# A change to a kernel

A Trainium2 kernel in raw Bass. Each change is traced through the code before it is run; then its result is given, and at the end why.

## The inputs

From the reference program:

~~~python
kernel_name = 'mk_perceiver_d2_seqx_r4_04de15'
~~~

The reference program's inputs, by name, type and shape:

~~~text
x: float32 [1, 256, 512]
ctx_2048: float32 [1, 4096, 512]
L0_xattn_ln_w: float32 [512]
L0_xattn_ln_b: float32 [512]
L0_xattn_wq: float32 [2048, 512]
L0_xattn_wq_scale: float32 []
L0_xattn_q_in_scale: float32 [512]
L0_xattn_wqx: float32 [2048, 512]
L0_xattn_wqx_scale: float32 []
L0_xattn_qx_in_scale: float32 [512]
L0_xattn_wk: float32 [1024, 512]
L0_xattn_wk_scale: float32 []
L0_xattn_k_in_scale: float32 [512]
L0_xattn_wv: float32 [1024, 512]
L0_xattn_wv_scale: float32 []
L0_xattn_v_in_scale: float32 [512]
L0_xattn_w_kv_x: float32 [2048, 512]
L0_xattn_qln_w: float32 [128]
L0_xattn_qln_b: float32 [128]
L0_xattn_kln_w: float32 [128]
L0_xattn_kln_b: float32 [128]
L0_xattn_qxln_w: float32 [128]
L0_xattn_qxln_b: float32 [128]
L0_xattn_kxln_w: float32 [128]
L0_xattn_kxln_b: float32 [128]
L0_xattn_wproj: float32 [512, 4096]
L0_xattn_proj_w_scale: float32 []
L0_xattn_proj_in_scale: float32 []
L0_xattn_proj_smooth: float32 [4096]
L0_attn_W_Q: float32 [16, 128, 512]
L0_attn_W_K: float32 [16, 128, 512]
L0_attn_W_V: float32 [16, 128, 512]
L0_attn_W_O: float32 [16, 512, 128]
L0_ffn_gate_w: float32 [2048, 512]
L0_ffn_up_w: float32 [2048, 512]
L0_ffn_down_w: float32 [512, 2048]
L1_xattn_Wq: float32 [512, 512]
L1_xattn_bq: float32 [512]
L1_xattn_Wkv: float32 [512, 1024]
L1_xattn_bkv: float32 [1024]
L1_xattn_Wp: float32 [512, 512]
L1_xattn_bp: float32 [512]
L1_attn_wq: float32 [2048, 512]
L1_attn_wk: float32 [512, 512]
L1_attn_wv: float32 [512, 512]
L1_attn_wo: float32 [512, 2048]
L1_ffn_gate_w: float32 [32, 512]
L1_ffn_w_gate_up: float32 [32, 512, 704]
L1_ffn_w_down: float32 [32, 352, 512]
L1_ffn_ws_gate_up: float32 [512, 1408]
L1_ffn_ws_down: float32 [704, 512]
~~~

## The kernel

This version passes the check below. Parts that the changes do not touch are left out, as marked.

~~~python
from contextlib import ExitStack
import concourse.bass as bass
import numpy as np
from concourse import mybir
F32 = mybir.dt.float32
BF16 = mybir.dt.bfloat16
U8 = mybir.dt.uint8
U16 = mybir.dt.uint16
U32 = mybir.dt.uint32
ALU = mybir.AluOpType
ACT = mybir.ActivationFunctionType
AX = mybir.AxisListType
P = 128
TOK = 256
NT = TOK // P
DM = 512
KC = DM // P
D = 128
SC = 4096
NCT = SC // P
NH = 16
NG = 8
EPS = 1e-5
# ... lines 24 to 27 left out
DECAY_HEADS_PER_GROUP = 4
# ... lines 29 to 35 left out
EG = 8
# ... lines 37 to 40 left out
class Stage:
# ... lines 42 to 44 left out
        self.memory = ExitStack()
        return self
    def sb(self, name, shape, dt=F32):
        return self.memory.enter_context(self.nc.sbuf_tensor(f"{self.name}_{name}", shape, dt))
    def ps(self, name, shape, dt=F32):
        return self.memory.enter_context(self.nc.psum_tensor(f"{self.name}_{name}", shape, dt))
    def sem(self, name):
        s = self.nc.alloc_semaphore(f"{self.name}_{name}")
        self.sems.append(s)
        return s
# ... lines 55 to 58 left out
class Chain:
    def __init__(self, eng, sem, base=0):
        self.eng, self.sem, self.base, self.n = eng, sem, base, 0
    def after(self, ins):
        self.n += 1
        ins.then_inc(self.sem, 1)
        self.eng.wait_ge(self.sem, self.base + self.n)
    def settle(self, ins):
        self.after(ins)
        self.n += 1
        self.eng.sem_inc(self.sem, 1)
def fp8_round(dve, link, y, power, shifted, out):
    link(dve.tensor_scalar(power.bitcast(U16), y.bitcast(U16), 0x7F80, None, ALU.bitwise_and))
# ... lines 72 to 125 stand in the diff
        q = [st.sb(f"q{e}", [P, 2, TOK]) for e in range(2)]
        k = [st.sb(f"k{e}", [P, TOK]) for e in range(2)]
        val = [st.sb(f"val{e}", [P, NT, D]) for e in range(2)]
        prob = [st.sb(f"prob{n}", [P, NT, TOK]) for n in range(4)]
        probT = [st.sb(f"probT{n}", [P, NT, TOK]) for n in range(4)]
        peak = st.sb("peak", [P, 4, NT])
# ... lines 132 to 135 left out
        scores = [st.ps(f"scores{n}", [P, NT, TOK]) for n in range(4)]
        tp = [st.ps(f"tp{u}", [P, NT, TOK]) for u in range(2)]
        out = [st.ps(f"out{e}", [P, 2, TOK]) for e in range(2)]
        names = "free staged scores shift exp norm turned probT out put dve"
        s_free, s_in, s_sc, s_sh, s_exp, s_norm, s_tp, s_pt, s_out, s_put, s_dve = (st.sem(n) for n in names.split())
        with nc.Block() as block:
            @block.gpsimd
            def _(pool):
                with pool.Fori(0, NG // 2) as i:
                    for e in range(2):
                        pool.wait_ge(s_out, i * 4 + (2 * e + 2))
                        pool.sem_inc(s_free, 1)
                        pool.wait_ge(s_free, i * 2 + (e + 1))
                        pool.tensor_copy(q[e][:, :, :], qT[:, bass.ds(i * 4 + 2 * e, 2), :]).then_inc(s_in, 1)
                        pool.tensor_copy(k[e][:, :], kT[:, bass.ds(i * 2 + e, 1), :].rearrange("p a n -> p (a n)")).then_inc(s_in, 1)
                        pool.tensor_copy(val[e][:, :, :], v[:, :, bass.ds(i * (2 * D) + e * D, D)]).then_inc(s_in, 1)
            @block.tensor
            def _(pe):
                pe.sem_inc(s_out, 4)
                pe.sem_inc(s_tp, 4)
                with pe.Fori(0, NG // 2) as i:
                    def weigh(n):
                        e, u = n // 2, n % 2
                        pe.wait_ge(s_pt, i * 4 + (n + 5))
                        if u == 0:
                            pe.wait_ge(s_put, i * 2 + (e + 1))
                        for kt in range(NT):
                            mm = pe.matmul(out[e][:, u, :], val[e][:, kt, :], probT[n][:, kt, :], start=(kt == 0), stop=(kt == 1))
                        mm.then_inc(s_out, 1)
# ... lines 165 to 225 left out
def wide_cross_attention_stage(nc, C, ctxT, s_ctx, w, s_w, wkv_dram, q_dram, vecs, inv_smooth, cat, units, early):
# ... lines 227 to 230 left out
    VR, SR = LAG + 1, LAG - 1
# ... lines 232 to 234 left out
    with Stage(nc, "wide") as st:
# ... lines 236 to 238 left out
        values = [st.sb(f"values{i}", [P, 4, D]) for i in range(VR)]
# ... lines 240 to 246 left out
        eps = st.sb("eps", [P, 1])
        stats = st.sb("stats", [P, 4, 6])
        mv = st.sb("mv", [P, 4, 2])
        std = st.sb("std", [P, 4])
        rstd = st.sb("rstd", [P, 4])
# ... lines 252 to 256 left out
        b = st.ps("turned", [P, 4, P])
# ... lines 258 to 266 left out
        with nc.Block() as block:
# ... lines 268 to 294 left out
            def _(pool):
# ... lines 296 to 298 left out
                for m in range(N):
# ... lines 300 to 305 left out
                    for j in range(lowest, 4):
# ... lines 307 to 309 left out
                        ins = pool.tensor_tensor(sums[0][:, :], before, part[:, j, :], ALU.add)
# ... lines 311 to 361 left out
                def turn(n):
                    pe.wait_ge(s_kn, n + 1)
                    if n >= 1:
                        pe.wait_ge(s_kt, n)
                    for j in range(4):
                        mm = pe.transpose(b[:, j, :], keys[n % 2][:, j, :], C["ident"][:, :])
                    mm.then_inc(s_t, 1)
# ... lines 369 to 427 left out
                def keep_values(m, h):
                    act.wait_ge(s_vp, 2 * (m - LATE) + h + 1)
                    if h == 0:
                        act.wait_ge(s_o, m - VR + 1)
                    act.copy(values[m % VR][:, 2 * h:2 * h + 2, :], a[h][:, :, D:]).then_inc(s_vk, 1)
# ... lines 433 to 572 left out
        lhs = st.sb("lhs", [P, 2 * NH, TOK], F32R)
        raw = [st.sb(f"raw{i}", [P, CH, DM]) for i in range(NRAW)]
        hi = [st.sb(f"hi{i}", [P, CH, DM], F32R) for i in range(NSPLIT)]
        lo = [st.sb(f"lo{i}", [P, CH, DM], F32R) for i in range(NSPLIT)]
        acc = [st.ps(f"acc{t}", [P, DM]) for t in range(NT)]
        s_raw = [st.sem(f"raw_loaded{i}") for i in range(NRAW)]
        s_q, s_mm, s_hi, s_lo, s_dve = (st.sem(n) for n in ("rounded", "products", "high", "low", "dve"))
        with nc.Block() as block:
            @block.sync
            def _(sp):
                for c in range(NCH):
                    if c >= NRAW:
                        sp.wait_ge(s_lo, c - NRAW + 1)
                    sp.dma_start(raw[c % NRAW][:, :, :], w_dram[c]).then_inc(s_raw[c % NRAW], 16)
            @block.scalar
            def _(act):
                for c in range(NCH // 2, NCH):
                    act.copy(lhs[:, CH * c:CH * (c + 1), :], cat[:, CH * c:CH * (c + 1), :]).then_inc(s_q, 1)
                for c in range(NCH):
                    act.wait_ge(s_raw[c % NRAW], 16 * (c // NRAW + 1))
                    if c >= NSPLIT:
                        act.wait_ge(s_mm, c - NSPLIT + 1)
                    act.copy(hi[c % NSPLIT][:, :, :], raw[c % NRAW][:, :, :]).then_inc(s_hi, 1)
# ... lines 596 to 645 left out
    wqkv, wo, deq, raw, s_w, s_wo, s_unit = loads
# ... lines 647 to 662 left out
        sc = [st.ps(f"scores{u}", [P, 3, P]) for u in range(2)]
        tp = st.ps("turned", [P, 4, P])
        op = st.ps("out", [P, 2, TOK])
        acc = [st.ps(f"acc{t}", [P, DM]) for t in range(NT)]
        names = "masks proj proj_copied scores masked shift exp inv norm turned kept probT out z acc dequantised dve"
        (s_mk, s_p, s_pc, s_sc, s_ms, s_sh, s_exp, s_inv, s_norm, s_tp, s_kept, s_pt, s_out, s_z, s_acc, s_deq, s_dve) = (
            st.sem(n) for n in names.split())
# ... lines 670 to 698 left out
            def _(pool):
                pool.memset(mask[:, :, :], 0.0).then_inc(s_mk, 1)
                pool.wait_ge(s_mk, 1)
                for b in (0, 2):
                    pool.affine_select(out=mask[:, b, :], in_=mask[:, b, :], compare_op=ALU.is_ge, fill=-1e9, base=0,
                                       pattern=[[-1, P]], channel_multiplier=1).then_inc(s_mk, 1)
# ... lines 705 to 896 left out
        xT = st.sb("xT", [P, KC, TOK])
# ... lines 898 to 905 left out
        tp = [st.ps(f"tp{e}", [P, DM]) for e in range(2)]
        acc = [st.ps(f"acc{t}", [P, DM]) for t in range(NT)]
        names = "dequantised turned copied gate_up exp used down dve"
        s_q, s_t, s_c, s_g, s_e, s_u, s_dn, s_dve = (st.sem(n) for n in names.split())
# ... lines 910 to 935 left out
                def keep(n):
                    act.wait_ge(s_t, n + 3)
                    act.copy(hT[:, n, :, :].rearrange("p a b -> p (a b)"), tp[n % 2][:, :]).then_inc(s_c, 1)
# ... lines 939 to 948 left out
                def turn(n):
                    pe.wait_ge(s_q, n + 1)
                    if n >= 2:
                        pe.wait_ge(s_c, n - 1)
                    for j in range(4):
                        mm = pe.transpose(tp[n % 2][:, j * P:(j + 1) * P], deq[n % 2][:, j * P:(j + 1) * P], C["ident"][:, :])
                    mm.then_inc(s_t, 1)
# ... lines 956 to 988 left out
            def sb(name, shape):
                return inner.enter_context(nc.sbuf_tensor(name, shape, F32))
# ... lines 991 to 998 left out
                def _(sp):
                    sp.dma_start(wqkv[0][:, :, :, :], A["wqkv0"][0]).then_inc(s_w[0], 16)
                    sp.dma_start(deq[0][:, :], early[0]).then_inc(s_unit[0], 16)
                    sp.dma_start(raw[0][:, :], A["ffn_units"][1]).then_inc(s_unit[1], 16)
                    sp.dma_start(deq[2][:, :], early[1]).then_inc(s_unit[2], 16)
                    sp.dma_start(wo[0][:, :, :], A["wo0"][0]).then_inc(s_wo[0], 16)
                    sp.dma_start(wqkv[1][:, :, :, :], A["wqkv0"][1]).then_inc(s_w[1], 16)
                    sp.dma_start(wo[1][:, :, :], A["wo0"][1]).then_inc(s_wo[1], 16)
            layernorm_stage(nc, "ln1", C, x, xT)
            causal_attention_stage(nc, C, xT, A, x, weights, early, (wqkv, wo, deq, raw, s_w, s_wo, s_unit))
        xn = memory.enter_context(nc.sbuf_tensor("xn2", [P, NT, DM], F32))
        xT = memory.enter_context(nc.sbuf_tensor("xT2", [P, KC, TOK], F32))
# ... lines 1011 to 1032 left out
        tp = [st.ps(f"tp{i}", [P, 4, TOK], BF16) for i in range(4)]
        s_mm, s_q, s_t, s_dve = (st.sem(n) for n in ("products", "rounded", "turned", "dve"))
# ... lines 1035 to 1086 left out
        values = st.sb("values", [P, NCT, P], BF16)
# ... lines 1088 to 1126 left out
        tiles = [(s[0], s[1], s[2] // 4) for s in order if s[0] == "key product" and s[2] % 4 == 0 or s[0] == "value product" and s[1] >= 1 and s[2] % 4 == 0
                 or s[0] == "finish"]
# ... lines 1129 to 1163 left out
                pool.tensor_copy(fold[:, :], C["ident"][:, 0:HD]).then_inc(s_fold, 1)
                for k in range(1, P // HD):
                    pool.wait_ge(s_fold, k)
                    pool.tensor_tensor(fold[:, :], fold[:, :], C["ident"][:, k * HD:(k + 1) * HD], ALU.add).then_inc(s_fold, 1)
# ... lines 1168 to 1315 left out
                def keep_values(c, j):
                    if j == 0:
                        act.wait_ge(s_wv, 32 * (c + 1))
                    if c >= 1:
                        act.wait_ge(s_vq, 4 * (c - 1) + j // 2 + 1)
                    act.wait_ge(s_vm, c * NS + j + 1)
                    src = a[j % 4] if c == 0 else vp
                    act.activation(vT[:, j * 512:(j + 1) * 512], src[:, :], ACT.Identity, bias=vbias[:, 0:1]).then_inc(s_vc, 1)
# ... lines 1324 to 1469 left out
def projection_stage(nc, name, zT, n_in, w_dram, bias_dram, x):
    with Stage(nc, name) as st:
        w = st.sb("w", [P, n_in, DM])
        bias = st.sb("bias", [P, DM])
        acc = [st.ps(f"acc{t}", [P, DM]) for t in range(NT)]
        s_in, s_mm, s_dve = (st.sem(n) for n in ("loaded", "products", "dve"))
        with nc.Block() as block:
            @block.sync
            def _(sp):
                sp.dma_start(w[:, :, :], w_dram).then_inc(s_in, 16)
                sp.dma_start(bias[:, :], bias_dram).then_inc(s_in, 16)
            @block.tensor
            def _(pe):
                pe.wait_ge(s_in, 32)
                for t in range(NT):
                    for j in range(n_in):
                        mm = pe.matmul(acc[t][:, :], zT[:, j, t * P:(t + 1) * P], w[:, j, :], start=(j == 0), stop=(j == n_in - 1))
                    mm.then_inc(s_mm, 1)
            @block.vector
            def _(dve):
                link = Chain(dve, s_dve).after
                dve.wait_ge(s_in, 32)
                for t in range(NT):
                    link(dve.tensor_tensor(x[:, t, :], x[:, t, :], bias[:, :], ALU.add))
                    dve.wait_ge(s_mm, t + 1)
                    link(dve.tensor_tensor(x[:, t, :], x[:, t, :], acc[t][:, :], ALU.add))
def build_int8_attention(nc, C, A, x):
    with ExitStack() as memory:
        def sb(name, shape, dt=F32):
            return memory.enter_context(nc.sbuf_tensor(name, shape, dt))
# ... lines 1500 to 1505 left out
        s_ctx = nc.alloc_semaphore("ctx_loaded_again")
        s_wq = nc.alloc_semaphore("query_weights_loaded")
        s_wk = nc.alloc_semaphore("key_weights_loaded")
        s_wv = nc.alloc_semaphore("value_weights_loaded")
        queries = ExitStack()
        xT, wq, bq = (queries.enter_context(nc.sbuf_tensor(n, shape, F32)) for n, shape in (
            ("xT3", [P, KC, TOK]), ("x_wq", [P, KC, DM]), ("x_bq", [P, DM])))
        with Stage(nc, "ctx2") as st:
            s_z = st.sem("zero")
            with nc.Block() as block:
                @block.sync
                def _(sp):
                    sp.dma_start(wq[:, :, :], A["x_wq"]).then_inc(s_wq, 16)
# ... lines 1519 to 1524 left out
                        sp.dma_start(ctxT[:, kc, :], A["ctxT"][:, kc, :]).then_inc(s_ctx, 16)
                @block.vector
                def _(dve):
                    dve.memset(qrows[:, :, :], 0.0).then_inc(s_z, 1)
        with queries:
            layernorm_stage(nc, "ln3", C, x, xT)
# ... lines 1531 to 1716 stand in the diff
    link(dve.reciprocal(e, e))
    link(dve.tensor_tensor(e, e, gate, ALU.mult))
    return dve.tensor_tensor(out, e, up, ALU.mult)
def experts_stage(nc, C, A, x, out):
    NW = 5
    NB = NE // BATCH
    TILES = [(e, f0, m) for e in range(2) for f0, m in F_TILES]
    W = P + 2 * NE
    with Stage(nc, "moe") as st:
        gw = st.sb("gw", [P, KC, NE])
        earlier = st.sb("earlier", [P, 2, P])
        before = st.sb("before", [P, NE, NE])
        limits = st.sb("limits", [P, EG + NE])
        stats = st.sb("stats", [P, NT, 6])
        mv = st.sb("mv", [P, NT, 2])
        veps = st.sb("veps", [P, NT])
        std = st.sb("std", [P, NT])
        rstd = st.sb("rstd", [P, NT])
        xn = st.sb("xn", [P, NT, DM])
        xhi = st.sb("xn_high", [P, NT, DM], F32R)
        xlo = st.sb("xn_low", [P, NT, DM], F32R)
        xT = st.sb("xT", [P, KC, TOK])
# ... lines 1739 to 1743 left out
        keep = st.sb("keep", [P, NT, EG])
# ... lines 1745 to 1754 left out
        both = [st.sb(f"both{n}", [P, 2, TOK]) for n in range(6)]
# ... lines 1756 to 1765 left out
        acc = [st.ps(f"acc{t}", [P, DM]) for t in range(NT)]
        bank = [st.ps(f"bank{i}", [P, DM]) for i in range(4)]
        py = st.ps("py", [P, DM])
# ... lines 1769 to 1772 left out
        turned = [b[:, :].rearrange("p (k n) -> p k n", k=2) for b in (py, misc)]
# ... lines 1774 to 1777 left out
        s_w = [st.sem(f"gate_up_loaded{i}") for i in range(NW)]
# ... lines 1779 to 1787 left out
        with nc.Block() as block:
# ... lines 1789 to 1823 left out
            def _(pool):
                pool.iota(places[:, :], [[1, CAP]], channel_multiplier=0, allow_small_or_imprecise_dtypes=True).then_inc(s_c, 1)
                for t in range(NT):
                    pool.tensor_copy(table[:, t, 0:P], C["ident"][:, :]).then_inc(s_c, 1)
                pool.wait_ge(s_xhi, 1)
                pool.tensor_tensor(xlo[:, :, :], xn[:, :, :], xhi[:, :, :].bitcast(F32), ALU.subtract).then_inc(s_xlo, 1)
# ... lines 1830 to 1985 left out
            def _(dve):
# ... lines 1987 to 2030 left out
                def pick(q):
                    for t in range(NT):
                        ins = dve.tensor_tensor(picks[:, q, t, :, :], places[:, :].unsqueeze(1).to_broadcast([P, BATCH, CAP]),
# ... lines 2034 to 2042 left out
                for t in range(NT):
                    pairs = table[:, t, P:].rearrange("p (e z) -> p e z", z=2)
                    link(dve.tensor_copy(pairs[:, :, 0], prob[:, t, :]))
                    ins = dve.tensor_tensor(pairs[:, :, 1], prob[:, t, :], pairs[:, :, 0].bitcast(F32), ALU.subtract)
# ... lines 2047 to 2056 left out
                def keep_places(e):
# ... lines 2058 to 2060 left out
                    dve.tensor_reduce(coef[e % 2][:, :], placed[:, :, P + 2 * e:P + 2 * e + 2], AX.XY, ALU.add).then_inc(s_coef, 1)
                    dve.tensor_copy(puts[e % 2][:, :, :], placed[:, :, 0:P]).then_inc(s_puts, 1)
                def low(e):
                    dve.wait_ge(s_yh, e + 1)
                    dve.scalar_tensor_tensor(out=ylo[e % 2][:, :], in0=py[0:CAP, :], scalar=coef[e % 2][:, 0:1],
                                             in1=yhi[e % 2][:, :].bitcast(F32), op0=ALU.mult, op1=ALU.subtract).then_inc(s_yl, 1)
# ... lines 2067 to 2070 left out
                    keep_places(e)
                    if e + 1 < NE:
                        hidden(e + 1)
                    low(e)
                dve.wait_ge(s_ret, NE)
                for t in range(NT):
# ... lines 2077 to 2085 stand in the diff
    x = {k: np.asarray(v) for k, v in inputs.items()}
    def columns(v):
        return v.reshape(-1, P).T
    def turned(w, cols):
        return w.reshape(-1, cols, w.shape[1] // P, P).transpose(0, 3, 2, 1)
    def everywhere(v):
        return np.broadcast_to(v.reshape(1, -1), (P, v.size))
    A["x"] = x["x"].reshape(NT, P, DM).transpose(1, 0, 2)
    A["ctxT"] = x["ctx_2048"].reshape(SC, KC, P).transpose(2, 1, 0)
    n = "L0_xattn_"
    A["ln2"] = np.stack([columns(x[n + "ln_w"]), columns(x[n + "ln_b"])], 1)
# ... lines 2097 to 2102 left out
        A[k] = turned(x[n + k], 512)
# ... lines 2104 to 2122 left out
    A["d_wo"] = x["L1_attn_wo"].reshape(DM, 4, 4, D).transpose(1, 3, 2, 0)
    A["m_gate"] = x["L1_ffn_gate_w"].reshape(NE, KC, P).transpose(2, 1, 0)
    ws = x["L1_ffn_ws_gate_up"].reshape(DM, 2, 2, EI).transpose(2, 0, 1, 3).reshape(2, DM, 2 * EI)
    A["m_gu"] = np.concatenate([x["L1_ffn_w_gate_up"], ws], 0).reshape(NEA, KC, P, 2 * EI).transpose(0, 2, 1, 3)
    down = np.concatenate([x["L1_ffn_w_down"], x["L1_ffn_ws_down"].reshape(2, EI, DM)], 0)
    A["m_down_a"] = down[:, 0:2 * P].reshape(NEA, 2, P, DM).transpose(0, 2, 1, 3)
    A["m_down_b"] = down[:, 2 * P:]
    A.update(constants())
    return {k: np.ascontiguousarray(v) for k, v in A.items()}
def constants():
    C = {}
# ... lines 2134 to 2150 stand in the diff
    C["before"] = np.broadcast_to((e[None, :] < e[:, None]).astype(np.float32), (P, NE, NE))
    order = [np.arange(n) for n in (EG, NE)]
    limits = [k - 0.5 - (n - 1 - i) for k, n, i in zip((TOPG, TOPK), (EG, NE), order)]
    C["limits"] = np.broadcast_to(np.concatenate(limits).astype(np.float32), (P, EG + NE))
    return C
def front_stage(nc, C, A, x, W, scales_of, qT, q_dram, kT, v):
    ln2, in_scales, scales, wscale, vecs, smooth, inv_smooth = scales_of
    HC = 4
    NRAW, NSPLIT, NMM = 3, 4, 4
    with Stage(nc, "front") as st:
        qxT = st.sb("qxT", [P, NH, TOK])
# ... lines 2162 to 2168 left out
        raw = [st.sb(f"raw{i}", [P, KC, HC * D]) for i in range(NRAW)]
        ring = [st.sb(f"split{i}", [P, 2, KC, HC * D], F32R) for i in range(NSPLIT)]
        scaled = [st.sb(f"scaled{i}", [P, HC * D]) for i in range(2)]
        xn = st.sb("xn", [P, NT, DM])
# ... lines 2173 to 2184 left out
        stats = [st.sb(f"stats{i}", [P, HC, 6]) for i in range(2)]
        mv = [st.sb(f"mv{i}", [P, HC, 2]) for i in range(2)]
        std = [st.sb(f"std{i}", [P, HC]) for i in range(2)]
        rstd = [st.sb(f"rstd{i}", [P, HC]) for i in range(2)]
        norm = [st.sb(f"norm{i}", [P, HC, D]) for i in range(2)]
        mmp = [st.ps(f"mmp{i}", [P, HC, D]) for i in range(NMM)]
        tp = [st.ps(f"tp{i}", [P, HC, D]) for i in range(4)]
        s_x, s_scale, s_vec = st.sem("x_loaded"), st.sem("in_scales_loaded"), st.sem("vectors_loaded")
        s_raw = [st.sem(f"raw_loaded{i}") for i in range(NRAW)]
# ... lines 2194 to 2197 left out
        def split(b):
            return ring[b % NSPLIT][:, 0, :, :], ring[b % NSPLIT][:, 1, :, :]
        def step_tile(s):
            return mmp[s % NMM], tp[s % 4]
        with nc.Block() as block:
# ... lines 2203 to 2227 left out
            def _(pool):
# ... lines 2229 to 2241 left out
                def low(n):
# ... lines 2243 to 2246 left out
                    ins = pool.tensor_tensor(lo[:, kc, :], scaled[n % 2][:, :], hi[:, kc, :].bitcast(F32), ALU.subtract)
# ... lines 2248 to 2277 left out
                def turn(s):
                    pe.wait_ge(s_norm, s + 1)
                    if s >= 4:
                        pe.wait_ge(s_put, s - 3)
                    for h in range(HC):
                        mm = pe.transpose(tp[s % 4][:, h, :], norm[s % 2][:, h, :], C["ident"][:, :])
                    mm.then_inc(s_tp, 1)
# ... lines 2285 to 2315 left out
                def put(s):
                    _, _, ln, dst, i = blocks[s // 2]
                    act.wait_ge(s_tp, s + 1)
                    act.activation(dst[:, 4 * i:4 * i + 4, s % 2 * P:(s % 2 + 1) * P], tp[s % 4][:, :, :], ACT.Identity,
                                   bias=vecs[:, ln[1]:ln[1] + 1], scale=vecs[:, ln[0]:ln[0] + 1]).then_inc(s_put, 1)
# ... lines 2321 to 2430 left out
    tiles = [t for n in range(3) for t in (("key", n), ("value", n))] + [("key", n) for n in range(3, ns)] + [("value", n) for n in range(3, ns)]
# ... lines 2432 to 2509 left out
        def sb(name, shape, dt=F32):
            return memory.enter_context(nc.sbuf_tensor(name, shape, dt))
        x = sb("x_res", [P, NT, DM])
        ident = sb("ident", [P, P])
        ident16 = sb("ident16", [P, P], BF16)
        C = {"ident": ident, "ident16": ident16}
# ... lines 2516 to 2519 left out
                def _(sp):
                    sp.dma_start(x[:, :, :], A["x"]).then_inc(s_in, 16)
                    sp.wait_ge(s_in, 16)
                @block.gpsimd
                def _(pool):
                    pool.memset(ident[:, :], 0.0).then_inc(s_c, 1)
                    pool.wait_ge(s_c, 1)
                    pool.affine_select(out=ident[:, :], in_=ident[:, :], compare_op=ALU.not_equal, fill=1.0, base=0,
                                       pattern=[[-1, P]], channel_multiplier=1).then_inc(s_c, 1)
                    pool.wait_ge(s_c, 2)
                    pool.tensor_copy(ident16[:, :], ident[:, :]).then_inc(s_c, 1)
# ... lines 2531 to 2536 left out
        def sb(name, shape, dt=F32):
            return memory.enter_context(nc.sbuf_tensor(name, shape, dt))
# ... lines 2539 to 2562 left out
                        def _(sp):
                            sp.dma_start(w[0][:, :, :], A["wkvx"][0]).then_inc(s_w[0], 16)
                            for kc in range(KC):
                                sp.dma_start(ctxT[:, kc, :], A["ctxT"][:, kc, :]).then_inc(s_ctx, 16)
# ... lines 2567 to 2576 left out
    A = {k: nc.dram_tensor(f"hbm_{k}", v.shape, mybir.dt.from_np(v.dtype), kind="ExternalInput").ap()
         for k, v in arrays.items()}
# ... lines 2579 to 2582 left out
~~~

## The check

Each version is built for the chip and then run in the instruction-level simulator with its race detector on. The run must end, and the outputs must be finite and agree with the reference within bounds. A version can fail by a data race, a semaphore race, a deadlock, NaN or inf, wrong values, a read of memory that it has not written, or a refusal by the build. The simulator fills memory that was never written with NaN and refuses most reads of bytes that still belong to an earlier tile. The race detector takes semaphore waits and drains, with what follows from them, as order. Queue order serves between TensorE's matmuls and transposes, except in the row-tile case below; on another engine it does not order a compute instruction's write after an earlier compute instruction's read, whatever the distance. It also counts as data races, when nothing orders them, two engines on one PSUM bank and 32-partition quadrant, reads included; two matmuls from different row tiles of one tiling mode into one bank and quadrant; and two Pool instructions in which different Q7 cores both read or both write the same 16 partitions, the cores being counted from each operand's start partition. A wait on an engine's compute instruction covers its earlier compute instructions. Most reads of SBUF or PSUM bytes last written under another tensor's name are refused, padding included.

## Change 1, to the kernel above

~~~diff
--- before.py
+++ after.py
@@ -72,54 +72,52 @@
     link(dve.tensor_scalar(power, power, FP8_LEAST_NORMAL, ROUND_FP8, ALU.max, ALU.mult))
     link(dve.tensor_tensor(shifted, y, power, ALU.add))
     link(dve.tensor_tensor(out, shifted, power, ALU.subtract))
-def layernorm_stage(nc, name, C, x, xT, xn=None, second=None):
+def layernorm_stage(nc, name, C, x, xT, xn=None, loads=None):
     with Stage(nc, name) as st:
         keep = xn if xn is not None else st.sb("xn", [P, NT, DM])
         stats = st.sb("stats", [P, NT, 6])
         mv = st.sb("mv", [P, NT, 2])
-        veps = st.sb("veps", [P, NT])
+        eps = st.sb("eps", [P, 1])
         std = st.sb("std", [P, NT])
         rstd = st.sb("rstd", [P, NT])
-        tp = [st.ps(f"tp{i}", [P, 2, TOK]) for i in range(2)]
-        s_var, s_std, s_norm, s_tp, s_dve = (st.sem(n) for n in ("var", "std", "norm", "tp", "dve"))
-        rounds = 2 if second is not None else 1
+        tp = [st.ps(f"tp{t}", [P, KC, P]) for t in range(NT)]
+        s_eps, s_var, s_std, s_norm, s_tp, s_dve = (st.sem(n) for n in ("eps", "var", "std", "norm", "tp", "dve"))
         with nc.Block() as block:
+            @block.sync
+            def _(sp):
+                if loads is not None:
+                    loads(sp)
+            @block.gpsimd
+            def _(pool):
+                pool.memset(eps[:, :], EPS).then_inc(s_eps, 1)
             @block.vector
             def _(dve):
                 link = Chain(dve, s_dve).after
-                for r in range(rounds):
-                    src = x if r == 0 else keep
-                    for t in range(NT):
-                        link(dve.bn_stats(stats[:, t, :], src[:, t, :]))
-                        link(dve.bn_aggr(mv[:, t, :], stats[:, t, :]))
-                    dve.tensor_scalar(veps[:, :], mv[:, :, 1], EPS, None, ALU.add).then_inc(s_var, 1)
-                    dve.wait_ge(s_std, r + 1)
-                    link(dve.reciprocal(rstd[:, :], std[:, :]))
-                    for t in range(NT):
-                        link(dve.tensor_scalar(keep[:, t, :], src[:, t, :], mv[:, t, 0:1], rstd[:, t:t + 1],
-                                               ALU.subtract, ALU.mult))
-                dve.nop().then_inc(s_norm, 1)
-                dve.wait_ge(s_tp, 1)
-                for kc in range(KC):
-                    src = tp[kc // 2][:, kc % 2, :]
-                    if second is None:
-                        link(dve.tensor_copy(xT[:, kc, :], src))
-                    else:
-                        link(dve.tensor_scalar(xT[:, kc, :], src, second[0][:, kc:kc + 1],
-                                               second[1][:, kc:kc + 1], ALU.mult, ALU.add))
+                for t in range(NT):
+                    link(dve.bn_stats(stats[:, t, :], x[:, t, :]))
+                    dve.bn_aggr(mv[:, t, :], stats[:, t, :]).then_inc(s_var, 1)
+                for t in range(NT):
+                    dve.wait_ge(s_std, t + 1)
+                    link(dve.reciprocal(rstd[:, t:t + 1], std[:, t:t + 1]))
+                    dve.tensor_scalar(keep[:, t, :], x[:, t, :], mv[:, t, 0:1], rstd[:, t:t + 1], ALU.subtract, ALU.mult) \
+                       .then_inc(s_norm, 1)
+                dve.wait_ge(s_tp, NT)
+                dve.tensor_copy(xT[:, :, P:], tp[1][:, :, :])
             @block.scalar
             def _(act):
-                for r in range(rounds):
-                    act.wait_ge(s_var, r + 1)
-                    act.activation(std[:, :], veps[:, :], ACT.Sqrt).then_inc(s_std, 1)
+                act.wait_ge(s_eps, 1)
+                for t in range(NT):
+                    act.wait_ge(s_var, t + 1)
+                    act.activation(std[:, t:t + 1], mv[:, t, 1:2], ACT.Sqrt, bias=eps[:, 0:1]).then_inc(s_std, 1)
+                act.wait_ge(s_tp, 1)
+                act.copy(xT[:, :, 0:P], tp[0][:, :, :])
             @block.tensor
             def _(pe):
-                pe.wait_ge(s_norm, 1)
-                for kc in range(KC):
-                    for t in range(NT):
-                        mm = pe.transpose(tp[kc // 2][:, kc % 2, t * P:(t + 1) * P],
-                                          keep[:, t, kc * P:(kc + 1) * P], C["ident"][:, :])
-                mm.then_inc(s_tp, 1)
+                for t in range(NT):
+                    pe.wait_ge(s_norm, t + 1)
+                    for kc in range(KC):
+                        mm = pe.transpose(tp[t][:, kc, :], keep[:, t, kc * P:(kc + 1) * P], C["ident"][:, :])
+                    mm.then_inc(s_tp, 1)
 def self_attention_stage(nc, C, qT, kT, v, inv_smooth, cat):
     scale = D**-0.5
     with Stage(nc, "self") as st:
@@ -1531,186 +1529,177 @@
             int8_queries_stage(nc, C, wq, bq, s_wq, xT, qrows, qscale)
         int8_cross_attention_stage(nc, C, A, ctxT, s_ctx, (wk, wv, kbias, vbias, s_wk, s_wv), qrows, qscale, outT)
         projection_stage(nc, "xout", outT, 4, A["x_wp"], A["x_bp"], x)
-def decay_attention_stage(nc, C, xT, A, x):
+def decay_attention_stage(nc, C, xT, A, x, loads):
     HG = DECAY_HEADS_PER_GROUP
     NGR = NH // HG
+    wq, wkv, wo, decay, rope, s_c, s_w, s_wo = loads
     with Stage(nc, "decay") as st:
-        wq = st.sb("wq", [P, KC, HG * D])
-        wkv = st.sb("wkv", [P, KC, 2 * D])
-        wo = st.sb("wo", [P, HG, DM])
-        decay = st.sb("decay", [P, HG, NT, TOK])
-        rope = st.sb("rope", [P, 2, TOK])
-        perm = st.sb("perm", [P, P])
-        zeros = st.sb("zeros", [P, DM])
         raw = [st.sb(f"raw{i}", [P, TOK]) for i in range(2)]
+        turned = [st.sb(f"turned{i}", [P, TOK]) for i in range(2)]
         cosp = [st.sb(f"cosp{i}", [P, TOK]) for i in range(2)]
         sinp = [st.sb(f"sinp{i}", [P, TOK]) for i in range(2)]
-        keyT = st.sb("keyT", [P, TOK])
+        keyT = [st.sb(f"keyT{i}", [P, TOK]) for i in range(2)]
+        val = [st.sb(f"val{i}", [P, NT, D]) for i in range(2)]
         query = [st.sb(f"query{i}", [P, TOK]) for i in range(2)]
-        val = st.sb("val", [P, NT, D])
-        sc = [st.sb(f"sc{i}", [P, NT, TOK]) for i in range(2)]
+        sc = [st.sb(f"sc{i}", [P, 3, P]) for i in range(2)]
         z = [st.sb(f"z{i}", [P, TOK]) for i in range(2)]
         pq = [st.ps(f"pq{i}", [P, TOK]) for i in range(2)]
-        pr = st.ps("pr", [P, TOK])
-        psc = [st.ps(f"psc{i}", [P, NT, TOK]) for i in range(2)]
+        pv = st.ps("pv", [P, NT, D])
+        psc = [st.ps(f"psc{i}", [P, 3, P]) for i in range(2)]
         po = st.ps("po", [P, TOK])
         acc = [st.ps(f"acc{t}", [P, DM]) for t in range(NT)]
-        s_c, s_w, s_wo = st.sem("constants"), st.sem("w_loaded"), st.sem("wo_loaded")
-        names = "zero proj raw rot rotated scores decayed out z acc val dve"
-        (s_zero, s_p, s_raw, s_rot, s_rd, s_s, s_sd, s_o, s_z, s_acc, s_v, s_dve) = (st.sem(n) for n in names.split())
-        NX = HG + 1
+        names = "projected raw turned cosine sine rotated values val scores faded out z acc added"
+        (s_p, s_raw, s_tn, s_cos, s_sin, s_rd, s_v, s_val, s_s, s_sd, s_o, s_z, s_acc, s_add) = (st.sem(n) for n in names.split())
+        tiles = [t for g in range(NGR) for t in [("key", g)] + [("query", HG * g + h) for h in range(HG)]]
+        tile_of = {t: n for n, t in enumerate(tiles)}
         with nc.Block() as block:
             @block.sync
             def _(sp):
-                sp.dma_start(rope[:, :, :], A["rope"]).then_inc(s_c, 16)
-                sp.dma_start(perm[:, :], A["perm"]).then_inc(s_c, 16)
-                with sp.Fori(0, NGR) as g:
-                    sp.wait_ge(s_p, g * NX + 1)
-                    sp.dma_start(wq[:, :, :], A["d_wq"][bass.ds(g, 1)].rearrange("a p k n -> (a p) k n")).then_inc(s_w, 16)
-                    sp.dma_start(wkv[:, :, :], A["d_wkv"][bass.ds(g, 1)].rearrange("a p k n -> (a p) k n")).then_inc(s_w, 16)
-                    sp.wait_ge(s_acc, g * HG + 1)
-                    sp.dma_start(wo[:, :, :], A["d_wo"][bass.ds(g, 1)].rearrange("a p k n -> (a p) k n")).then_inc(s_wo, 16)
-                    sp.dma_start(decay[:, :, :, :], A["decay"][bass.ds(g, 1)].rearrange("a p h t n -> (a p) h t n")).then_inc(s_wo, 16)
-            @block.gpsimd
-            def _(pool):
-                pool.memset(zeros[:, :], 0.0).then_inc(s_zero, 1)
+                for g in range(2, NGR):
+                    sp.wait_ge(s_p, tile_of["query", HG * (g - 1) - 1] + 1)
+                    sp.wait_ge(s_v, g - 1)
+                    sp.dma_start(wq[g % 2][:, :, :], A["d_wq"][g]).then_inc(s_w[g % 2], 16)
+                    sp.dma_start(wkv[g % 2][:, :, :], A["d_wkv"][g]).then_inc(s_w[g % 2], 16)
+                    sp.wait_ge(s_sd, HG * (g - 1))
+                    sp.dma_start(decay[g % 2][:, :, :, :], A["decay"][g]).then_inc(s_wo[g % 2], 16)
+                    sp.wait_ge(s_acc, HG * (g - 1))
+                    sp.dma_start(wo[g % 2][:, :, :], A["d_wo"][g]).then_inc(s_wo[g % 2], 16)
             @block.tensor
             def _(pe):
-                for started in (s_p, s_acc, s_s, s_o):
-                    pe.sem_inc(started, 1)
-                pe.wait_ge(s_zero, 1)
-                pe.wait_ge(s_c, 32)
-                for t in range(NT):
-                    pe.matmul(acc[t][:, :], C["ident"][:, :], zeros[:, :], start=True, stop=False, skip_group_check=True)
-                with pe.Fori(0, NGR) as g:
-                    pe.wait_ge(s_w, g * 32 + 32)
-                    def project(n):
-                        pe.wait_ge(s_raw, g * NX + max(n - 1, 0) + 1)
+                def project(tile):
+                    what, i = tile
+                    n = tile_of[tile]
+                    g = i if what == "key" else i // HG
+                    if what == "key":
+                        pe.wait_ge(s_w[g % 2], 32 * (g // 2 + 1))
+                    if n >= 2:
+                        pe.wait_ge(s_tn, n - 1)
+                    for kc in range(KC):
+                        lhs = wkv[g % 2][:, kc, 0:D] if what == "key" else wq[g % 2][:, kc, i % HG * D:(i % HG + 1) * D]
+                        mm = pe.matmul(pq[n % 2][:, :], lhs, xT[:, kc, :], start=(kc == 0), stop=(kc == KC - 1))
+                    mm.then_inc(s_p, 1)
+                def values(g):
+                    if g >= 1:
+                        pe.wait_ge(s_val, g)
+                    for t in range(NT):
                         for kc in range(KC):
-                            lhs = wkv[:, kc, 0:D] if n == 0 else wq[:, kc, (n - 1) * D:n * D]
-                            mm = pe.matmul(pq[n % 2][:, :], lhs, xT[:, kc, :], start=(kc == 0), stop=(kc == KC - 1))
-                        mm.then_inc(s_p, 1)
-                    def rotate(n):
-                        pe.wait_ge(s_raw, g * NX + n + 1 + 1)
-                        pe.wait_ge(s_rd, g * NX + n + 1)
-                        pe.matmul(pr[:, :], perm[:, :], raw[n % 2][:, :], start=True, stop=True).then_inc(s_rot, 1)
-                    def values():
-                        pe.wait_ge(s_sd, g * HG + 1)
-                        for t in range(NT):
-                            for kc in range(KC):
-                                mm = pe.matmul(psc[1][:, t, 0:D], xT[:, kc, t * P:(t + 1) * P], wkv[:, kc, D:],
-                                               start=(kc == 0), stop=(kc == KC - 1))
-                        mm.then_inc(s_v, 1)
-                    def scores(h):
-                        pe.wait_ge(s_rd, g * NX + h + 2 + 1)
-                        if h >= 1:
-                            pe.wait_ge(s_v, g * 2 + 2)
-                        pe.wait_ge(s_sd, g * HG + max(h - 1, 0) + 1)
-                        for jt in range(NT):
-                            mm = pe.matmul(psc[h % 2][:, jt, :], keyT[:, jt * P:(jt + 1) * P], query[h % 2][:, :],
-                                           start=True, stop=True)
-                        mm.then_inc(s_s, 1)
-                    def weigh(h):
-                        pe.wait_ge(s_v, g * 2 + 2)
-                        pe.wait_ge(s_sd, g * HG + h + 1 + 1)
-                        pe.wait_ge(s_z, g * HG + h + 1)
-                        for jt in range(NT):
-                            mm = pe.matmul(po[:, :], val[:, jt, :], sc[h % 2][:, jt, :], start=(jt == 0), stop=(jt == NT - 1))
-                        mm.then_inc(s_o, 1)
-                    def output(h):
-                        if h == 0:
-                            pe.wait_ge(s_wo, g * 32 + 32)
-                        pe.wait_ge(s_z, g * HG + h + 1 + 1)
-                        for t in range(NT):
-                            mm = pe.matmul(acc[t][:, :], z[h % 2][:, t * P:(t + 1) * P], wo[:, h, :], start=False, stop=False,
-                                           skip_group_check=True)
-                        mm.then_inc(s_acc, 1)
-                    project(0)
-                    project(1)
-                    rotate(0)
-                    values()
-                    rotate(1)
-                    project(2)
-                    rotate(2)
-                    scores(0)
-                    project(3)
-                    rotate(3)
-                    scores(1)
-                    weigh(0)
-                    project(4)
-                    rotate(4)
-                    output(0)
-                    weigh(1)
-                    scores(2)
-                    output(1)
-                    scores(3)
-                    weigh(2)
-                    output(2)
-                    weigh(3)
-                    output(3)
+                            mm = pe.matmul(pv[:, t, :], xT[:, kc, t * P:(t + 1) * P], wkv[g % 2][:, kc, D:],
+                                           start=(kc == 0), stop=(kc == KC - 1))
+                    mm.then_inc(s_v, 1)
+                def scores(h):
+                    pe.wait_ge(s_rd, tile_of["query", h] + 1)
+                    if h >= 2:
+                        pe.wait_ge(s_sd, h - 1)
+                    key = keyT[h // HG % 2]
+                    pe.matmul(psc[h % 2][:, 0:2, :], key[:, 0:P], query[h % 2][:, :].rearrange("p (a b) -> p a b", b=P), start=True, stop=True)
+                    pe.matmul(psc[h % 2][:, 2, :], key[:, P:], query[h % 2][:, P:], start=True, stop=True).then_inc(s_s, 1)
+                def weigh(h):
+                    g = h // HG
+                    if h % HG == 0:
+                        pe.wait_ge(s_val, g + 1)
+                    pe.wait_ge(s_sd, h + 1)
+                    if h >= 1:
+                        pe.wait_ge(s_z, h)
+                    pe.matmul(po[:, 0:P], val[g % 2][:, 0, :], sc[h % 2][:, 0, :], start=True, stop=True)
+                    for jt in range(NT):
+                        mm = pe.matmul(po[:, P:], val[g % 2][:, jt, :], sc[h % 2][:, 1 + jt, :], start=(jt == 0), stop=(jt == NT - 1))
+                    mm.then_inc(s_o, 1)
+                def output(h):
+                    g = h // HG
+                    if h % HG == 0:
+                        pe.wait_ge(s_wo[g % 2], 32 * (g // 2 + 1))
+                    pe.wait_ge(s_z, h + 1)
+                    for t in range(NT):
+                        mm = pe.matmul(acc[t][:, :], z[h % 2][:, t * P:(t + 1) * P], wo[g % 2][:, h % HG, :],
+                                       start=(h == 0), stop=(h == NH - 1))
+                    mm.then_inc(s_acc, 1)
+                project(("key", 0))
+                for n in range(NH + 3):
+                    if n < NH:
+                        project(("query", n))
+                        if n % HG == 0:
+                            values(n // HG)
+                        if n % HG == HG - 1 and n + 1 < NH:
+                            project(("key", n // HG + 1))
+                    if 1 <= n <= NH:
+                        scores(n - 1)
+                    if 2 <= n <= NH + 1:
+                        weigh(n - 2)
+                    if n >= 3:
+                        output(n - 3)
             @block.scalar
             def _(act):
-                for started in (s_raw, s_z):
-                    act.sem_inc(started, 1)
-                with act.Fori(0, NGR) as g:
-                    def keep(n):
-                        act.wait_ge(s_p, g * NX + n + 1 + 1)
-                        act.wait_ge(s_rd, g * NX + max(n - 1, 0) + 1)
-                        act.copy(raw[n % 2][:, :], pq[n % 2][:, :]).then_inc(s_raw, 1)
-                    def put(h):
-                        act.wait_ge(s_o, g * HG + h + 1 + 1)
-                        act.wait_ge(s_acc, g * HG + max(h - 1, 0) + 1)
-                        act.copy(z[h % 2][:, :], po[:, :]).then_inc(s_z, 1)
-                    keep(0)
-                    keep(1)
-                    act.wait_ge(s_v, g * 2 + 1)
-                    act.copy(val[:, :, :], psc[1][:, :, 0:D]).then_inc(s_v, 1)
-                    keep(2)
-                    keep(3)
-                    put(0)
-                    keep(4)
-                    put(1)
-                    put(2)
-                    put(3)
+                def turn(tile):
+                    n = tile_of[tile]
+                    act.wait_ge(s_p, n + 1)
+                    if n >= 2:
+                        act.wait_ge(s_cos, n - 1)
+                        act.wait_ge(s_sin, n - 1)
+                    act.copy(raw[n % 2][:, :], pq[n % 2][:, :]).then_inc(s_raw, 1)
+                    act.copy(turned[n % 2][0:D // 2, :], pq[n % 2][D // 2:D, :])
+                    act.copy(turned[n % 2][D // 2:D, :], pq[n % 2][0:D // 2, :]).then_inc(s_tn, 1)
+                def keep_values(g):
+                    act.wait_ge(s_v, g + 1)
+                    if g >= 2:
+                        act.wait_ge(s_o, HG * (g - 1))
+                    act.copy(val[g % 2][:, :, :], pv[:, :, :]).then_inc(s_val, 1)
+                def put(h):
+                    act.wait_ge(s_o, h + 1)
+                    if h >= 2:
+                        act.wait_ge(s_acc, h - 1)
+                    act.copy(z[h % 2][:, :], po[:, :]).then_inc(s_z, 1)
+                turn(("key", 0))
+                for n in range(NH + 2):
+                    if n < NH:
+                        turn(("query", n))
+                        if n % HG == 0:
+                            keep_values(n // HG)
+                        if n % HG == HG - 1 and n + 1 < NH:
+                            turn(("key", n // HG + 1))
+                    if n >= 2:
+                        put(n - 2)
             @block.vector
             def _(dve):
-                for started in (s_rd, s_sd):
-                    dve.sem_inc(started, 1)
-                PER = NX
-                dve.wait_ge(s_c, 32)
-                with dve.Fori(0, NGR) as g:
-                    chain = Chain(dve, s_dve, g * PER)
-                    link = chain.after
-                    def rotate(n):
-                        dve.wait_ge(s_raw, g * NX + n + 1 + 1)
-                        dve.tensor_tensor(cosp[n % 2][:, :], raw[n % 2][:, :], rope[:, 0, :], ALU.mult)
-                        dve.wait_ge(s_rot, g * NX + n + 1)
-                        link(dve.tensor_tensor(sinp[n % 2][:, :], pr[:, :], rope[:, 1, :], ALU.mult))
-                        if n == 0:
-                            dve.wait_ge(s_s, g * HG + 1)
-                        else:
-                            dve.wait_ge(s_s, g * HG + max(n - 2, 0) + 1)
-                        dst = keyT if n == 0 else query[(n - 1) % 2]
-                        dve.tensor_tensor(dst[:, :], cosp[n % 2][:, :], sinp[n % 2][:, :], ALU.add).then_inc(s_rd, 1)
-                    def fade(h):
-                        if h == 0:
-                            dve.wait_ge(s_wo, g * 32 + 32)
-                        dve.wait_ge(s_s, g * HG + h + 1 + 1)
-                        dve.wait_ge(s_o, g * HG + max(h - 1, 0) + 1)
-                        dve.tensor_tensor(sc[h % 2][:, :, :], psc[h % 2][:, :, :], decay[:, h, :, :], ALU.mult).then_inc(s_sd, 1)
-                    rotate(0)
-                    rotate(1)
-                    rotate(2)
-                    fade(0)
-                    rotate(3)
-                    fade(1)
-                    rotate(4)
-                    fade(2)
-                    fade(3)
-                    assert chain.n == PER, chain.n
-                dve.wait_ge(s_acc, NH + 1)
+                def rotate(tile):
+                    what, i = tile
+                    n = tile_of[tile]
+                    dve.wait_ge(s_raw, n + 1)
+                    if n >= 2:
+                        dve.wait_ge(s_rd, n - 1)
+                    dve.tensor_tensor(cosp[n % 2][:, :], raw[n % 2][:, :], rope[:, 0, :], ALU.mult).then_inc(s_cos, 1)
+                    dve.wait_ge(s_tn, n + 1)
+                    dve.tensor_tensor(sinp[n % 2][:, :], turned[n % 2][:, :], rope[:, 1, :], ALU.mult).then_inc(s_sin, 1)
+                    dve.wait_ge(s_cos, n + 1)
+                    dve.wait_ge(s_sin, n + 1)
+                    if what == "key":
+                        dst = keyT[i % 2]
+                        if i >= 2:
+                            dve.wait_ge(s_s, HG * (i - 1))
+                    else:
+                        dst = query[i % 2]
+                        if i >= 2:
+                            dve.wait_ge(s_s, i - 1)
+                    dve.tensor_tensor(dst[:, :], cosp[n % 2][:, :], sinp[n % 2][:, :], ALU.add).then_inc(s_rd, 1)
+                def fade(h):
+                    g = h // HG
+                    if h % HG == 0:
+                        dve.wait_ge(s_wo[g % 2], 32 * (g // 2 + 1))
+                    dve.wait_ge(s_s, h + 1)
+                    if h >= 2:
+                        dve.wait_ge(s_o, h - 1)
+                    dve.tensor_tensor(sc[h % 2][:, :, :], psc[h % 2][:, :, :], decay[g % 2][:, h % HG, :, :], ALU.mult).then_inc(s_sd, 1)
+                dve.wait_ge(s_c, 16)
+                rotate(("key", 0))
+                for n in range(NH + 1):
+                    if n < NH:
+                        rotate(("query", n))
+                        if n % HG == HG - 1 and n + 1 < NH:
+                            rotate(("key", n // HG + 1))
+                    if n >= 1:
+                        fade(n - 1)
+                dve.wait_ge(s_acc, NH)
                 for t in range(NT):
-                    dve.tensor_tensor(x[:, t, :], x[:, t, :], acc[t][:, :], ALU.add)
+                    dve.tensor_tensor(x[:, t, :], x[:, t, :], acc[t][:, :], ALU.add).then_inc(s_add, 1)
 SILU_LINKS = 3
 def silu_product(dve, link, e, gate, up, out):
     link(dve.tensor_scalar(e, e, 1.0, None, ALU.add))
@@ -2077,9 +2066,27 @@
                     dve.tensor_tensor(x[:, t, :], x[:, t, :], acc[t][:, :], ALU.add).then_inc(s_add, 1)
 def build_last(nc, C, A, x, out):
     with ExitStack() as memory:
-        xT = memory.enter_context(nc.sbuf_tensor("xT4", [P, KC, TOK], F32))
-        layernorm_stage(nc, "ln4", C, x, xT)
-        decay_attention_stage(nc, C, xT, A, x)
+        def sb(name, shape):
+            return memory.enter_context(nc.sbuf_tensor(name, shape, F32))
+        xT = sb("xT4", [P, KC, TOK])
+        HG = DECAY_HEADS_PER_GROUP
+        wq = [sb(f"decay_wq{e}", [P, KC, HG * D]) for e in range(2)]
+        wkv = [sb(f"decay_wkv{e}", [P, KC, 2 * D]) for e in range(2)]
+        wo = [sb(f"decay_wo{e}", [P, HG, DM]) for e in range(2)]
+        decay = [sb(f"decay_decay{e}", [P, HG, 3, P]) for e in range(2)]
+        rope = sb("decay_rope", [P, 2, TOK])
+        s_c = nc.alloc_semaphore("rope_loaded")
+        s_w, s_wo = ([nc.alloc_semaphore(f"decay_{n}_loaded{e}") for e in range(2)] for n in ("w", "wo"))
+        def loads(sp):
+            for e in range(2):
+                sp.dma_start(wkv[e][:, :, :], A["d_wkv"][e]).then_inc(s_w[e], 16)
+                sp.dma_start(wq[e][:, :, :], A["d_wq"][e]).then_inc(s_w[e], 16)
+                if e == 0:
+                    sp.dma_start(rope[:, :, :], A["rope"]).then_inc(s_c, 16)
+                sp.dma_start(decay[e][:, :, :, :], A["decay"][e]).then_inc(s_wo[e], 16)
+                sp.dma_start(wo[e][:, :, :], A["d_wo"][e]).then_inc(s_wo[e], 16)
+        layernorm_stage(nc, "ln4", C, x, xT, loads=loads)
+        decay_attention_stage(nc, C, xT, A, x, (wq, wkv, wo, decay, rope, s_c, s_w, s_wo))
     experts_stage(nc, C, A, x, out)
 def arrange(inputs):
     A = {}
@@ -2134,17 +2141,14 @@
     inv_freq = 1.0 / 10000.0 ** (np.arange(0, D, 2, dtype=np.float32) / np.float32(D))
     freq = np.arange(TOK, dtype=np.float32)[:, None] * inv_freq[None, :].astype(np.float32)
     turn = np.concatenate([freq, freq], 1).T
-    C["rope"] = np.stack([np.cos(turn), np.sin(turn)], 1).astype(np.float32)
-    perm = np.zeros((P, P), np.float32)
-    half = np.arange(P // 2)
-    perm[half + P // 2, half] = -1.0
-    perm[half, half + P // 2] = 1.0
-    C["perm"] = perm
+    sign = np.where(np.arange(D) < D // 2, -1.0, 1.0)[:, None]
+    C["rope"] = np.stack([np.cos(turn), sign * np.sin(turn)], 1).astype(np.float32)
     i = np.arange(TOK)
     lam = 2.0 ** (-8.0 * np.arange(1, NH + 1) / NH)
     gap = i[None, :] - i[:, None]
     decay = np.where(gap >= 0, np.exp(-lam[:, None, None] * np.maximum(gap, 0)), 0.0).astype(np.float32)
-    C["decay"] = decay.reshape(4, 4, NT, P, TOK).transpose(0, 3, 1, 2, 4)
+    decay = decay.reshape(4, 4, NT, P, NT, P)
+    C["decay"] = np.stack([decay[:, :, 0, :, 0], decay[:, :, 0, :, 1], decay[:, :, 1, :, 1]], 3).transpose(0, 2, 1, 3, 4)
     r = np.arange(P)
     C["earlier"] = np.stack([(r[:, None] < r[None, :]).astype(np.float32), np.ones((P, P), np.float32)], 1)
     e = np.arange(NE)
~~~

### Trace

1. The diff in order.
- `layernorm_stage`: `second` becomes `loads`. There is `eps` [P,1] in place of `veps`, and `tp` is two [P,KC,P] PSUM tiles. `s_eps` is new, the statistics go per tile, and the `xT` copy is split between ACT and DVE.
- `decay_attention_stage`: weights and decay come from the caller in pairs, rope as a single tensor. `perm`, `zeros` and `pr` go. `turned`, `pv`, doubled `keyT` and `val`, three-block scores, unrolled loops and new semaphores arrive.
- `build_last`: ten SBUF tensors, five semaphores, and the function `loads`.
- `constants`: signed sine, no `perm`, decay cut to three blocks.

2. Layernorm statistics. For t=0, `link(dve.bn_stats(...))` precedes `bn_aggr`, which increments `s_var` to 1. ACT waits `s_eps` 1 and `s_var` 1, then writes std column 0. DVE waits `s_std` 1, links the reciprocal, and writes `keep[:, 0, :]`. Is `mv[:, 0, 0:1]` safe for DVE, given that `bn_aggr` is not linked? `s_std` 1 follows ACT's wait on `s_var` 1, so that write is complete. t=1 is the same with 2. The result is 1/sqrt(var+EPS), as before.

3. Layernorm transposes. Each `tp[t]` is 4*128*4 = 2048 bytes, one bank. PE waits `s_norm` t+1, writes four blocks, and increments `s_tp`. ACT at `s_tp` 1 reads `tp[0]` while PE may write `tp[1]`: another bank. DVE waits 2 and reads `tp[1]`. The `xT` halves 0:P and P: are disjoint, and block kc lands in `xT[:, kc, ...]`, the right layout. The last copies carry no increment. The old decay stage likewise ended its block with unlinked writes of `x` that the expert stage then used, so the block's exit supplies that order; its own lines are left out. The printed calls for ln1, ln3 and ln4 do not use `second`; other callers are left out.

4. Preloads. Bytes per partition: wq 2*8192, wkv 2*4096, wo 2*8192, decay 2*6144, rope 2048 and xT 4096, near 59 KiB. `experts_stage` is called after the `with`, so they are released by then. Who writes each tensor before its first read? `loads` does, for e=0 and 1, each pair counted on its own semaphore: `s_w[e]` 32, `s_wo[e]` 32, `s_c` 16. PE waits `s_w` 32, and DVE and PE each wait `s_wo` 32, full totals, which the Trainium skill's page on DMA requires when several transfers share a count.

5. Reloads, g=2. SP waits `s_p` >= tile_of[query 3]+1 = 5 and `s_v` >= 1, which covers every read of `wq[0]` and `wkv[0]`. It waits `s_sd` 4 before decay and `s_acc` 4 before wo. Can the new increments race PE's wait of `s_wo[0]` >= 32 in `output(0)`? `s_sd` 4 needs `fade(3)`, hence `scores(3)` at PE trip 4, issued after the wait in `output(0)` at trip 3. DVE's own wait is in `fade(0)`. For g=3, `s_sd` 8 needs `scores(7)` at trip 8, after `output(4)` at trip 7. `s_w[0]` is waited at 32 before key 0 is projected, ahead of `s_p` 5. Each wait has one set of increments.

6. PSUM. The tiles are pq0, pq1, pv, psc0, psc1, po, acc0 and acc1: eight banks if each is padded. The passing causal stage puts [P,3,P] scores ahead of [P,DM] accumulators, which would straddle banks without padding; the old decay stage also took eight. Groups within a bank: `psc` has two single complete matmuls. `po` finishes 0:P before P: starts. `pv` finishes t=0 before t=1. By the Trainium skill's PSUM page a first matmul clears bits and not data, so a finished group keeps its values. Each `acc` bank has one group, from h=0 to h=15.

7. PSUM reuse. `project` tile n waits `s_tn` n-1: the third ACT copy of tile n-2, covering the earlier two. `values(g)` waits `s_val` g. `scores(h)` waits `s_sd` h-1. `weigh(h)` waits `s_z` h. No bank is read by one engine while PE writes it.

8. SBUF reuse. `turn` n waits `s_cos` and `s_sin` n-1, the readers of raw and turned two tiles back. `rotate` waits `s_rd` n-1 for cosp and sinp, then both products of tile n. For `query[i % 2]` it waits `s_s` i-1, which is `scores(i-2)`. Key 2 waits `s_s` 4, all heads of group 0; key 3 waits 8. `keep_values(2)` waits `s_o` 4. `fade(h)` waits `s_o` h-1, and `put(h)` waits `s_acc` h-1. All match parity.

9. Rotation values. `turned[0:64]` takes pq[64:128] and the other half the reverse; sine is negated for rows under 64. The old perm gave out[i] = -raw[i+64] for i<64 and +raw[i-64] above. Equal. The ACT copies start at partitions 64 and 0, in dim 0; the Trainium skill does not say that input and output starts must match. The DVE product's inputs both start at 0.

10. Decay values. The reshape gives (g,h,jt,p,it,q). The stack picks (0,0), (0,1), (1,1) at axis 3; the transpose gives (g,P,h,3,P), which matches the tile. Scores blocks 0 and 1 are key tile 0 with both query tiles, and block 2 is key tile 1 with query tile 1. `weigh` uses sc 0 for the first half and sc 1, 2 for the second. The omitted block was zero by causality.

11. Does the order lock? PE trip 3: query 3 (tile 4) needs `s_tn` 3; key 1 (tile 5) needs `s_tn` 4, made in ACT trip 2 before `put(0)`. `scores(2)` needs `s_rd` 4, made in DVE trip 2. `weigh(1)` needs `s_sd` 2 and `s_z` 1, both from trip 2. ACT trip 3 needs `s_p` 6 and `s_cos` 4, then `put(1)` needs `s_o` 2 from PE trip 3. DVE `fade(2)` needs `s_s` 3. Trip 7: key 2 needs the g=2 load, gated at `s_p` 5. `fade(8)` in DVE trip 9 needs wo for g=2, gated by `s_acc` 4 from PE trip 6. Key 3 at trip 11 needs `s_p` 10 and `s_v` 2, long met. The end is `put(15)` in ACT trip 17, `output(15)` in PE trip 18, and then DVE's wait for `s_acc` 16. No cycle.

12. No fault is found. The riskiest new access is the reload of `decay[0]` and `wo[0]` on the shared `s_wo[0]`; `sp.wait_ge(s_sd, HG * (g - 1))` and `sp.wait_ge(s_acc, HG * (g - 1))` close it. Residual risk lies in left-out callers and in the block exit. A pass is the forecast.

Verdict before the run: it passes the check (chance of passing: 89 in 100).

### Result

The version passed the check. It also gave the right result on a Trainium2 chip.

## Why change 1 passed

A near version failed with a data race:

~~~text
PsumBankConflict: PSUM bank conflict (core 0): Activation READ(decay_pq0) and the earlier DVE READ(decay_pq0) both use PSUM bank 0, partitions 64-95, and nothing orders them: the earlier instruction is DVE instruction #3169 and engine Activation is only synchronized with DVE instructions through #3168.
Prior Instruction I-20416 : DVE TensorTensor wait:S[decay_projected]>=1 out=[dt.float32@decay_cosp0_set:[[256, 128], [1, 256]]] in=[dt.float32@decay_pq0_set:[[256, 128], [1, 256]], dt.float32@decay_rope_set:[[512, 128], [1, 256]]] op=AluOpType.mult  update:S[decay_cosine]++1
[cut]
~~~

From that version to this one:

~~~diff
--- before.py
+++ after.py
@@ -1535,4 +1535,5 @@
     wq, wkv, wo, decay, rope, s_c, s_w, s_wo = loads
     with Stage(nc, "decay") as st:
+        raw = [st.sb(f"raw{i}", [P, TOK]) for i in range(2)]
         turned = [st.sb(f"turned{i}", [P, TOK]) for i in range(2)]
         cosp = [st.sb(f"cosp{i}", [P, TOK]) for i in range(2)]
@@ -1548,6 +1549,6 @@
         po = st.ps("po", [P, TOK])
         acc = [st.ps(f"acc{t}", [P, DM]) for t in range(NT)]
-        names = "projected turned cosine sine rotated values val scores faded out z acc added"
-        (s_p, s_tn, s_cos, s_sin, s_rd, s_v, s_val, s_s, s_sd, s_o, s_z, s_acc, s_add) = (st.sem(n) for n in names.split())
+        names = "projected raw turned cosine sine rotated values val scores faded out z acc added"
+        (s_p, s_raw, s_tn, s_cos, s_sin, s_rd, s_v, s_val, s_s, s_sd, s_o, s_z, s_acc, s_add) = (st.sem(n) for n in names.split())
         tiles = [t for g in range(NGR) for t in [("key", g)] + [("query", HG * g + h) for h in range(HG)]]
         tile_of = {t: n for n, t in enumerate(tiles)}
@@ -1573,5 +1574,4 @@
                         pe.wait_ge(s_w[g % 2], 32 * (g // 2 + 1))
                     if n >= 2:
-                        pe.wait_ge(s_cos, n - 1)
                         pe.wait_ge(s_tn, n - 1)
                     for kc in range(KC):
@@ -1634,5 +1634,7 @@
                     act.wait_ge(s_p, n + 1)
                     if n >= 2:
+                        act.wait_ge(s_cos, n - 1)
                         act.wait_ge(s_sin, n - 1)
+                    act.copy(raw[n % 2][:, :], pq[n % 2][:, :]).then_inc(s_raw, 1)
                     act.copy(turned[n % 2][0:D // 2, :], pq[n % 2][D // 2:D, :])
                     act.copy(turned[n % 2][D // 2:D, :], pq[n % 2][0:D // 2, :]).then_inc(s_tn, 1)
@@ -1662,8 +1664,8 @@
                     what, i = tile
                     n = tile_of[tile]
-                    dve.wait_ge(s_p, n + 1)
+                    dve.wait_ge(s_raw, n + 1)
                     if n >= 2:
                         dve.wait_ge(s_rd, n - 1)
-                    dve.tensor_tensor(cosp[n % 2][:, :], pq[n % 2][:, :], rope[:, 0, :], ALU.mult).then_inc(s_cos, 1)
+                    dve.tensor_tensor(cosp[n % 2][:, :], raw[n % 2][:, :], rope[:, 0, :], ALU.mult).then_inc(s_cos, 1)
                     dve.wait_ge(s_tn, n + 1)
                     dve.tensor_tensor(sinp[n % 2][:, :], turned[n % 2][:, :], rope[:, 1, :], ALU.mult).then_inc(s_sin, 1)
~~~

The easiest place to break was the projection bank `pq[n % 2]`. The checker counts two engines on one PSUM bank and quadrant, when nothing orders them, as a race, reads included; the check states this, and the Trainium skill's PSUM page says that such reads at the same time raise a hardware error.

The near version had the DVE product read `pq[n % 2]`, while `turn` on ACT read the same tile for `turned`. Both were released by `s_p`, and nothing ordered them. The message names exactly this: `Activation READ(decay_pq0)` against DVE's `TensorTensor`, which waits on `decay_projected` >= 1, in bank 0, partitions 64-95. ACT's side is likely `act.copy(turned[n % 2][0:D // 2, :], pq[n % 2][D // 2:D, :])`, since it starts at partition 64.

Here `act.copy(raw[n % 2][:, :], pq[n % 2][:, :]).then_inc(s_raw, 1)` comes first, and DVE's cosine product reads `raw` in place of `pq`, after `dve.wait_ge(s_raw, n + 1)`; its sine product reads `turned`, also in SBUF. ACT is then the only reader of `pq`, so `pe.wait_ge(s_tn, n - 1)` alone lets PE reuse the bank: that increment sits on ACT's last copy. The new buffer is kept by `act.wait_ge(s_cos, n - 1)`, because the cosine product is now the reader of `raw`. The other banks also have a single reader: `pv` and `po` ACT, `psc` and `acc` DVE.

The trace in hindsight. The forecast was right. Steps 7 and 8 came nearest to the cause, with the `s_tn` wait on PE and the `s_cos` wait on `raw`. Step 7 tests only "read by one engine while PE writes it"; it never asks whether two engines read one bank, which is the near version's fault, so the decisive risk was not stated.

One step is false: step 4, "near 59 KiB". The sum is 16384 + 8192 + 16384 + 12288 + 2048 + 4096 = 59392 bytes, 58 KiB.

Steps 3 and 12 leaned on left-out lines for the block exit and other callers, and step 6 on bank padding; the pass settles these for the check. The separate run on a chip gave the right result.

To carry over. When a PSUM tile gets consumers on two engines, check that their reads are ordered against each other as well as against the TensorE writes. If one engine copies the tile to SBUF for the other, check the wait on that copy and the wait that guards the copy's reuse.
